# A change to a kernel

A Trainium2 kernel in Tile for eight cores. Each change is traced through the code before it is run; then its result is given, and at the end why.

## The inputs

From the reference program:

~~~python
kernel_name = 'mk_flamingo_gated_d1_seqx_r2_b7317b'
~~~

The reference program's inputs, by name, type and shape, before any split over the cores:

~~~text
x: bfloat16 [16, 224, 512]
ctx_1024: bfloat16 [16, 750, 512]
ctxb_2048x32: bfloat16 [16, 750, 32]
g_xattn: bfloat16 [1]
g_ffn: bfloat16 [1]
L0_xattn_Wq: bfloat16 [512, 512]
L0_xattn_bq: bfloat16 [512]
L0_xattn_Wk: bfloat16 [512, 512]
L0_xattn_bk: bfloat16 [512]
L0_xattn_Wv: bfloat16 [512, 512]
L0_xattn_bv: bfloat16 [512]
L0_xattn_Wo: bfloat16 [512, 512]
L0_xattn_bo: bfloat16 [512]
L0_ffn_router_w: bfloat16 [512, 16]
L0_ffn_wg_r: bfloat16 [16, 512, 128]
L0_ffn_wu_r: bfloat16 [16, 512, 128]
L0_ffn_wd_r: bfloat16 [16, 128, 512]
L0_ffn_wg_s: bfloat16 [2, 512, 256]
L0_ffn_wu_s: bfloat16 [2, 512, 256]
L0_ffn_wd_s: bfloat16 [2, 256, 512]
~~~

## The kernel

This version passes the check below. Parts that the changes do not touch are left out, as marked.

~~~python
import concourse.bass as bass
import concourse.tile as tile
from concourse import mybir
from concourse.masks import make_identity
F32 = mybir.dt.float32
F16 = mybir.dt.float16
BF16 = mybir.dt.bfloat16
I32 = mybir.dt.int32
U32 = mybir.dt.uint32
ALU = mybir.AluOpType
ACT = mybir.ActivationFunctionType
AX = mybir.AxisListType
SCALE = 1.0 / 32.0 ** 0.5
SAFE = 64.0
SAFE2 = (SAFE / SCALE) ** 2
NE = 16
KP = 125
def input_shard_spec():
    b = ("core_a", "core_b", "hbm")
    return {
        "x": (b, None, None),
        "ctx_1024": (b, None, None),
        "ctxb_2048x32": (b, None, None),
    }
def rstd_newton(nc, pool, var, rstd, shape, tag):
    v = pool.tile(shape, F32, name="nv" + tag)
    yi = pool.tile(shape, I32, name="nyi" + tag)
    a = pool.tile(shape, F32, name="na" + tag)
    y = pool.tile(shape, F32, name="ny" + tag)
# ... lines 30 to 38 left out
PB = 10
WARM = 9
TS = 64
TSH = 6
NV = 6
NT = NE + NV
NS = NT * TS
NC = NS // 128
NG = (NT + 3) // 4
def kernel(tc, ins, outs):
# ... lines 49 to 53 left out
    with es:
        cp = es.enter_context(tc.sbuf_pool(name="const", bufs=1))
        wk = es.enter_context(tc.sbuf_pool(name="work", bufs=2))
        es2 = ExitStack()
        ap_ = es2.enter_context(tc.sbuf_pool(name="attn", bufs=1))
        dp = es.enter_context(tc.tile_pool(name="dram", bufs=1, space=bass.MemoryType.DRAM))
        pp = es.enter_context(tc.psum_pool(name="psA", bufs=1))
        x_sb = ap_.tile([112, 4, 512], BF16, name="x_sb")
        en_sb = ap_.tile([KP, 12, 32], BF16, name="en_sb")
        bt = cp.tile([12, 128], BF16, name="bt")
        bo_bc = ap_.tile([112, 512], BF16, name="bo_bc")
        g_sb = cp.tile([128, 2], BF16, name="g_sb")
        wq = ap_.tile([128, 4, 512], BF16, name="wq")
        wkk = ap_.tile([128, 4, 512], BF16, name="wkk")
        wv = ap_.tile([128, 4, 512], BF16, name="wv")
        wo = cp.tile([128, 4, 512], BF16, name="wo")
        rw = cp.tile([128, 4, 16], BF16, name="rw")
        wgs = cp.tile([128, 2, 4, 256], BF16, name="wgs")
        wus = cp.tile([128, 2, 4, 256], BF16, name="wus")
        wds = cp.tile([128, 4, 512], BF16, name="wds")
        wgr = cp.tile([128, 16, 4, 128], BF16, name="wgr")
        wur = cp.tile([128, 16, 4, 128], BF16, name="wur")
        wdr = cp.tile([128, 16, 512], BF16, name="wdr")
        def ctx_tile(b):
            return ap_.tile([KP, 6, 512], BF16, name="ctx_sb", tag="ctx")
        def load_ctx(b, t):
            for h in range(2):
                nc.sync.dma_start(out=t[:, 3 * h : 3 * h + 3, :], in_=ctx[b].rearrange("(p k) d -> p k d", k=6)[:, 3 * h : 3 * h + 3, :])
        def load_x(b):
            nc.sync.dma_start(out=x_sb[:, 2 * b : 2 * b + 2, :], in_=x[b].rearrange("(i p) d -> p i d", p=112))
        ctx_sb = [ctx_tile(0), None]
        def load_en(b):
            nc.sync.dma_start(out=en_sb[:, b * 6 : b * 6 + 6, :], in_=en[b].rearrange("(p k) d -> p k d", k=6))
# ... lines 87 to 112 left out
        wz = cp.tile([128, 128], BF16, name="wz")
        nc.vector.memset(wz[:], 0.0)
        idf = cp.tile([128, 128], F32, name="idf")
        make_identity(nc, idf[:])
        idb = cp.tile([128, 128], BF16, name="idb")
        idh = cp.tile([128, 128], F16, name="idh")
        ones_b = cp.tile([128, 32], BF16, name="ones_b")
        nc.vector.memset(ones_b[:], 1.0)
        ones_f = cp.tile([2, 128], F32, name="ones_f")
        nc.vector.memset(ones_f[:], 1.0)
        hm = cp.tile([128, 4], BF16, name="hm")
# ... lines 124 to 126 left out
        hmf = cp.tile([128, 4], F32, name="hmf")
        nc.vector.tensor_copy(hmf[:], hm[:])
        io_ri = cp.tile([112, 112], I32, name="io_ri")
        nc.gpsimd.iota(io_ri[:], pattern=[[1, 112]], base=0, channel_multiplier=0)
        io_ci = cp.tile([112, 1], I32, name="io_ci")
        nc.gpsimd.iota(io_ci[:], pattern=[[0, 1]], base=0, channel_multiplier=1)
        io_r = cp.tile([112, 112], F32, name="io_r")
        io_c = cp.tile([112, 1], F32, name="io_c")
        tri = cp.tile([112, 112], BF16, name="tri")
        onesm = cp.tile([112, 112], BF16, name="onesm")
        u64 = cp.tile([16, 16], BF16, name="u64")
        u1 = cp.tile([16, 16], BF16, name="u1")
        def route_consts():
            nc.vector.tensor_copy(io_r[:], io_ri[:])
            nc.vector.tensor_copy(io_c[:], io_ci[:])
            nc.vector.memset(onesm[:], 1.0)
            nc.vector.tensor_scalar(tri[:], io_r[:], io_c[:], None, op0=ALU.is_gt)
            nc.vector.tensor_scalar(u64[:], io_r[0:16, 0:16], io_c[0:16], float(TS), op0=ALU.is_gt, op1=ALU.mult)
            nc.vector.tensor_scalar(u1[:], io_r[0:16, 0:16], io_c[0:16], None, op0=ALU.is_ge)
        tg = cp.tile([128, 2], F32, name="tg")
        xnT = ap_.tile([128, 4, 448], F16, name="xnT")
        qT = ap_.tile([128, 4, 448], F16, name="qT")
        kT = ap_.tile([128, 4, 2, 6, 128], F16, name="kT")
        v_sb = ap_.tile([KP, 12, 512], BF16, name="v_sb")
        oT = cp.tile([128, 4, 448], F16, name="oT")
        gate_bc = ap_.tile([128, 2, 750], F16, name="gate_bc")
        bs = ap_.tile([112, 512], F32, name="bs")
        xb = cp.tile([112, 4, 512], F32, name="xb")
        x2 = xb
        xn2T = cp.tile([128, 4, 448], F16, name="xn2T")
        bcol = cp.tile([128, 12], F32, name="bcol")
        flag_i = cp.tile([1, 1], I32, name="flag_i")
        xs_d = [dp.tile([NS, 512], F16, name=f"xs_d{b}") for b in range(1)]
        y_d = [dp.tile([NS, 512], BF16, name=f"y_d{b}") for b in range(1)]
        posu = [cp.tile([112, 4], U32, name=f"posu{b}") for b in range(1)]
        expi = [cp.tile([1, NV], I32, name=f"expi{b}") for b in range(1)]
        w2s = cp.tile([112, 2, 2], F32, name="w2s")
        combT_d = dp.tile([16, 224], F16, name="combT_d")
        comb1 = [None]
        zt = ap_.tile([128, 512], F16, name="zt")
        nc.gpsimd.memset(zt[:], 0.0)
        mx = cp.tile([128, 12], F32, name="mx")
# ... lines 169 to 171 left out
        def mmt(shape, dt, name):
            return pp.tile(shape, dt, name=name, tag="mm", bufs=2)
        def sct():
            return pp.tile([128, 2, 512], F32, name="sc", tag="sc", bufs=3)
        def scv(shape, dt, name):
            return pp.tile(shape, dt, name=name, tag="sc", bufs=3)
        gh = wk.tile([KP, 12], F32, name="gh", bufs=1)
        def gate1(b):
            bb = slice(b * 6, b * 6 + 6)
            es_ = wk.tile([KP, 6], F32, name="es_")
            em = wk.tile([KP, 1], F32, name="em")
            nc.vector.tensor_reduce(es_[:], en_sb[:, bb, :], axis=AX.X, op=ALU.add, apply_absolute_value=True)
            nc.vector.tensor_reduce(em[:], es_[:], axis=AX.X, op=ALU.max)
            return es_, em
        def gate1t(em):
            emt = mmt([1, KP], F32, "emt")
            nc.tensor.transpose(emt[:], em[:], idf[0:KP, 0:KP])
            return emt
        def gate2(b, es_, emt):
            em1 = wk.tile([1, 1], F32, name="em1")
            nc.vector.tensor_reduce(em1[:], emt[:], axis=AX.X, op=ALU.max)
            nc.vector.tensor_scalar(em1[:], em1[:], 32e-8, None, op0=ALU.add)
            nc.vector.reciprocal(em1[:], em1[:])
            emb = mmt([KP, 1], F32, "emb")
            nc.tensor.matmul(emb[:], lhsT=ones_f[0:1, 0:KP], rhs=em1[:], start=True, stop=True)
            gt = wk.tile([KP, 6], F32, name="gt")
            nc.vector.tensor_scalar(gt[:], es_[:], emb[:], 0.1, op0=ALU.mult, op1=ALU.is_gt)
            nc.vector.tensor_scalar(gh[:, b * 6 : b * 6 + 6], gt[:], 0.9, 0.1, op0=ALU.mult, op1=ALU.add)
            gw = ap_.tile([KP, 6, 128], F16, name="gw", tag="gw")
            nc.gpsimd.tensor_copy(gw[:], gh[:, b * 6 : b * 6 + 6].unsqueeze(2).to_broadcast([KP, 6, 128]))
            return gw
        def gate3(b, gw):
            for c in range(2):
                gp = mmt([128, 3, KP], F32, "gp")
                for j in range(3):
                    nc.tensor.matmul(gp[:, j, :], lhsT=gw[:, c * 3 + j, :], rhs=idh[0:KP, 0:KP], start=True, stop=True)
                nc.scalar.activation(gate_bc[:, b, c * 375 : c * 375 + 375], gp[:].rearrange("p a c -> p (a c)"), ACT.Copy)
        def ln1a(b):
            mv = wk.tile([112, 2, 2], F32, name="mv", bufs=1)
            for i in range(2):
                st = wk.tile([112, 6], F32, name="st")
                nc.vector.bn_stats(st[:], x_sb[:, 2 * b + i, :])
                nc.vector.bn_aggr(mv[:, i, :], st[:])
            return mv
        def ln1b(b, mv):
            rs = wk.tile([112, 2, 1], F32, name="rs", bufs=1)
            rstd_newton(nc, wk, mv[:, :, 1:2], rs[:], [112, 2, 1], "1")
            xns = []
            for i in range(2):
                xn = wk.tile([112, 512], F16, name="xn")
                nc.vector.tensor_scalar(xn[:], x_sb[:, 2 * b + i, :], mv[:, i, 0:1], rs[:, i, :], op0=ALU.subtract, op1=ALU.mult)
                xns.append(xn)
            return xns
        def ln1_t(b, xns):
            for i in range(2):
                t = 2 * b + i
                tp = mmt([128, 4, 112], F16, "tp")
                for k in range(4):
                    nc.tensor.transpose(tp[:, k, :], xns[i][:].rearrange("p (a k) -> p k a", k=4)[:, k, :], idh[0:112, 0:112])
                nc.scalar.activation(xnT[:, :, t * 112 : t * 112 + 112], tp[:], ACT.Copy)
        def qproj(b):
            for d2 in range(2):
                qp = mmt([128, 2, 224], F32, "qp")
                for j in range(2):
                    for k in range(4):
                        d = d2 * 2 + j
                        nc.tensor.matmul(qp[:, j, :], lhsT=wq[:, k, d * 128 : d * 128 + 128], rhs=xnT[:, k, b * 224 : b * 224 + 224], start=(k == 0), stop=(k == 3))
                for j in range(2):
                    d = d2 * 2 + j
                    nc.vector.tensor_scalar(qT[:, d, b * 224 : b * 224 + 224], qp[:, j, :], bcol[:, d : d + 1], None, op0=ALU.add)
        ctxT = {}
        def ctx_transpose(b, kts):
            if b not in ctxT:
                ctxT[b] = ap_.tile([128, 4, 750], BF16, name="ctxT", tag="ctxT")
            for kt in kts:
                tp = mmt([128, 4, 128], BF16, "tpc")
                for k in range(4):
                    nc.tensor.transpose(tp[:, k, 0:KP], ctx_sb[b][:, kt, :].rearrange("p (a k) -> p k a", k=4)[:, k, :], idb[0:KP, 0:KP])
                dst = ctxT[b][:, :, kt * KP : kt * KP + KP]
                if b == 0 and kt not in (3, 4):
                    nc.scalar.activation(dst, tp[:, :, 0:KP], ACT.Copy)
                else:
                    nc.vector.tensor_copy(dst, tp[:, :, 0:KP])
# ... lines 255 to 267 left out
        def vproj(b, kts):
            for kt in kts:
                vp = mmt([KP, 512], F32, "vp")
                for k in range(4):
                    nc.tensor.matmul(vp[:], lhsT=ctxT[b][:, k, kt * KP : kt * KP + KP], rhs=wv[:, k, :], start=(k == 0), stop=(k == 3))
                if kt == kts[-1]:
                    nc.scalar.activation(v_sb[:, b * 6 + kt, :], vp[:], ACT.Copy)
                else:
                    nc.vector.tensor_copy(v_sb[:, b * 6 + kt, :], vp[:])
        pt = {}
        def scores(b, d, half):
            units = [(0, 0), (0, 1), (1, 0)] if half == 0 else [(1, 1), (2, 0), (2, 1)]
            scs = [sct() for _ in units]
            def mm(u, kk, hh):
                kp_, hp = units[u]
                h, kt = hp * 2 + hh, kp_ * 2 + kk
                nc.tensor.matmul(
                    scs[u][:, hh, kk * 224 : kk * 224 + 224],
                    lhsT=kT[32 * h : 32 * h + 32, d, b, kt, :], rhs=qT[32 * h : 32 * h + 32, d, b * 224 : b * 224 + 224],
                    start=True, stop=True,
                )
            for kk in range(2):
                for u in range(2):
                    for hh in range(2):
                        mm(u, kk, hh)
            for kk in range(2):
                for hh in range(2):
                    mm(2, kk, hh)
            for u, (kp_, hp) in enumerate(units):
                p = ap_.tile([128, 2, 448], BF16, name="p", tag="p", bufs=PB)
                nc.scalar.activation(p[:], scs[u][:, :, 0:448], ACT.Exp, scale=SCALE)
                pt[(b, d, kp_, hp)] = p
            if (b, d) == (1, 3):
                return
            hp = half
            ps = ap_.tile([128, 2, 448], BF16, name="ps", tag="ps", bufs=4)
            nc.gpsimd.tensor_tensor(ps[:], pt[(b, d, 0, hp)][:], pt[(b, d, 1, hp)][:], op=ALU.add)
            pt[(b, d, hp)] = ps
        def pv(b, d):
            acc = mmt([128, 2, 224], F32, "acc")
            def val(kts, hs):
                for kt in kts:
                    for h in hs:
                        p = pt[(b, d, kt // 2, h // 2)]
                        nc.tensor.matmul(
                            acc[32 * h : 32 * h + 32, 0, :], lhsT=v_sb[:, b * 6 + kt, d * 128 + h * 32 : d * 128 + h * 32 + 32],
                            rhs=p[0:KP, h % 2, (kt % 2) * 224 : (kt % 2) * 224 + 224],
                            start=(kt == 0), stop=(kt == 5), skip_group_check=True, tile_position=(0, 32 * h),
                        )
            def den(src, hs, last):
                for kk in range(2):
                    for h in hs:
                        p = pt[(b, d, h // 2)] if src == 3 else pt[(b, d, src, h // 2)]
                        nc.tensor.matmul(
                            acc[32 * h : 32 * h + 32, 1, :], lhsT=ones_b[0:KP, :], rhs=p[0:KP, h % 2, kk * 224 : kk * 224 + 224],
                            start=False, stop=(last and kk == 1), skip_group_check=True, tile_position=(0, 32 * h),
                        )
            if (b, d) == (1, 3):
                val(range(4), range(4))
                den(0, range(4), False)
                den(1, range(4), False)
                val((4, 5), (0, 1))
                den(2, (0, 1), True)
                den(2, (2, 3), True)
                val((4, 5), (2, 3))
            else:
                val(range(6), range(4))
                den(2, range(4), False)
                den(3, range(4), True)
            r = wk.tile([128, 224], F32, name="r")
            nc.scalar.activation(r[:], acc[:, 1, :], ACT.Ln)
            nc.scalar.activation(r[:], r[:], ACT.Exp, scale=-1.0)
            nc.vector.tensor_tensor(oT[:, d, b * 224 : b * 224 + 224], acc[:, 0, :], r[:], op=ALU.mult)
        def norms_sq(b):
            qs = ap_.tile([128, 4, 224], BF16, name="qsq")
            nc.gpsimd.tensor_tensor(qs[:], qT[:, :, b * 224 : b * 224 + 224], qT[:, :, b * 224 : b * 224 + 224], op=ALU.mult)
            return qs
        ksqs = {}
        def ksq_(b, d):
            ks = ap_.tile([128, 6, 128], BF16, name="ksq", bufs=3)
            nc.gpsimd.tensor_tensor(ks[:], kT[:, d, b], kT[:, d, b], op=ALU.mult)
            ksqs[(b, d)] = ks
        def norms(b, ds, qs=None):
            nk = mmt([128, 20, 4], F32, "nk")
            for i, d in enumerate(ds):
                for j in range(6):
                    nc.tensor.matmul(nk[:, i * 6 + j, :], lhsT=ksqs[(b, d)][:, j, :], rhs=hm[:], start=True, stop=True)
            if qs is not None:
                for d in range(4):
                    for i in range(2):
                        nc.tensor.matmul(nk[0:112, 12 + d * 2 + i, :], lhsT=qs[:, d, i * 112 : i * 112 + 112], rhs=hm[:], start=True, stop=True)
                nc.vector.tensor_reduce(mx[0:112, b : b + 1], nk[0:112, 12:20, :].rearrange("p a b -> p (a b)"), axis=AX.X, op=ALU.max)
            nc.vector.tensor_reduce(mx[:, 4 + 2 * b + ds[0] // 2 : 5 + 2 * b + ds[0] // 2], nk[:, 0:12, :].rearrange("p a b -> p (a b)"), axis=AX.X, op=ALU.max)
        def bound():
            m1 = wk.tile([128, 2], F32, name="m1", bufs=1)
# ... lines 363 to 367 left out
            m2 = wk.tile([1, 2], F32, name="m2", bufs=1)
            nc.vector.tensor_reduce(m2[:], mxt[:], axis=AX.X, op=ALU.max)
            m3 = wk.tile([1, 1], F32, name="m3", bufs=1)
# ... lines 371 to 373 left out
        bvw = ap_.tile([128, 4, 112], BF16, name="bvw")
        def bias_pre():
            for d in range(4):
                nc.gpsimd.tensor_copy(bvw[:, d, :], bcol[:, 8 + d : 9 + d].to_broadcast([128, 112]))
        def bias_out():
            bp = mmt([112, 512], F32, "bp")
            for d in range(4):
                nc.tensor.matmul(bp[:], lhsT=bvw[:, d, :], rhs=wo[:, d, :], start=(d == 0), stop=(d == 3))
            nc.vector.tensor_tensor(bs[:], bp[:], bo_bc[:], op=ALU.add)
            nc.vector.tensor_scalar(bs[:], bs[:], tg[0:112, 0:1], None, op0=ALU.mult)
        def set_xb(ts):
            for t in ts:
                nc.gpsimd.tensor_tensor(xb[:, t, :], x_sb[:, t, :], bs[:], op=ALU.add)
        def oproj(b, mv2, psf):
            for i in range(2):
                t = b * 2 + i
                op2 = psf([112, 512], F32, "op2")
                for d in range(4):
                    nc.tensor.matmul(op2[:], lhsT=oT[:, d, t * 112 : t * 112 + 112], rhs=wo[:, d, :], start=(d == 0), stop=(d == 3))
                nc.vector.scalar_tensor_tensor(x2[:, t, :], in0=op2[:], scalar=tg[0:112, 0:1], in1=xb[:, t, :], op0=ALU.mult, op1=ALU.add)
                st2 = wk.tile([112, 6], F32, name="st2")
                nc.vector.bn_stats(st2[:], x2[:, t, :])
                nc.vector.bn_aggr(mv2[:, i, :], st2[:])
        def ln2(b, psf):
            mv2 = wk.tile([112, 2, 2], F32, name="mv2")
            rs2 = wk.tile([112, 2, 1], F32, name="rs2")
            oproj(b, mv2, psf)
            rstd_newton(nc, wk, mv2[:, :, 1:2], rs2[:], [112, 2, 1], "2")
            xns = []
            for i in range(2):
                t = b * 2 + i
                xn = wk.tile([112, 512], F16, name="xn2", bufs=4)
                nc.vector.tensor_scalar(xn[:], x2[:, t, :], mv2[:, i, 0:1], rs2[:, i, :], op0=ALU.subtract, op1=ALU.mult)
                xns.append(xn)
            return xns
        def ln2_t(b, xns, psf, act):
            for i in range(2):
                t = b * 2 + i
                tp = psf([128, 4, 112], F16, "tp2")
                for k in range(4):
                    nc.tensor.transpose(tp[:, k, :], xns[i][:].rearrange("p (a k) -> p k a", k=4)[:, k, :], idh[0:112, 0:112])
                if act:
                    nc.scalar.activation(xn2T[:, :, t * 112 : t * 112 + 112], tp[:], ACT.Copy)
                else:
                    nc.vector.tensor_copy(xn2T[:, :, t * 112 : t * 112 + 112], tp[:])
        def router(b, psf):
            lp = psf([112, 2, 16], F32, "lp")
            for i in range(2):
                t = b * 2 + i
                for k in range(4):
                    nc.tensor.matmul(lp[:, i, :], lhsT=xn2T[:, k, t * 112 : t * 112 + 112], rhs=rw[:, k, :], start=(k == 0), stop=(k == 3))
            lg = wk.tile([112, 2, 16], F32, name="lg")
            nc.vector.tensor_copy(lg[:], lp[:])
            t8 = wk.tile([112, 2, 8], F32, name="t8")
            i8 = wk.tile([112, 2, 8], U32, name="i8")
            nm2 = wk.tile([112, 2, 1], F32, name="nm2")
            ee = wk.tile([112, 2, 16], F32, name="ee")
            zz = wk.tile([112, 2], F32, name="zz")
            e2 = wk.tile([112, 2, 2], F32, name="e2")
            for i in range(2):
                nc.vector.max(t8[:, i, :], lg[:, i, :])
                nc.vector.max_index(i8[:, i, :], t8[:, i, :], lg[:, i, :])
            nc.vector.tensor_scalar(nm2[:], t8[:, :, 0:1], -1.0, None, op0=ALU.mult)
            for i in range(2):
                nc.scalar.activation(ee[:, i, :], lg[:, i, :], ACT.Exp, bias=nm2[:, i, :], accum_out=zz[:, i : i + 1])
                nc.scalar.activation(e2[:, i, :], t8[:, i, 0:2], ACT.Exp, bias=nm2[:, i, :])
            sm = wk.tile([112, 2], F32, name="sm2")
            nc.vector.tensor_reduce(sm[:], e2[:], axis=AX.X, op=ALU.add)
            nc.vector.scalar_tensor_tensor(sm[:], in0=zz[:], scalar=1e-9, in1=sm[:], op0=ALU.mult, op1=ALU.add)
            nc.vector.reciprocal(sm[:], sm[:])
            fi = wk.tile([112, 2, 2], F32, name="fi")
            nc.vector.tensor_copy(fi[:], i8[:, :, 0:2])
            if b == 1:
                w2 = wk.tile([112, 2, 2], F32, name="w2")
                nc.vector.tensor_tensor(w2[:], e2[:], sm[:].unsqueeze(2).to_broadcast([112, 2, 2]), op=ALU.mult)
                comb = wk.tile([112, 2, 16], F32, name="comb")
                c2 = wk.tile([112, 2, 16], F32, name="c2")
                for i in range(2):
                    nc.vector.tensor_scalar(comb[:, i, :], io_r[:, 0:16], fi[:, i, 0:1], w2[:, i, 0:1], op0=ALU.is_equal, op1=ALU.mult)
                    nc.vector.tensor_scalar(c2[:, i, :], io_r[:, 0:16], fi[:, i, 1:2], w2[:, i, 1:2], op0=ALU.is_equal, op1=ALU.mult)
                nc.vector.tensor_tensor(comb[:], comb[:], c2[:], op=ALU.add)
                return comb
            nc.vector.scalar_tensor_tensor(
                w2s[:], in0=e2[:], scalar=tg[0:112, 1:2], in1=sm[:].unsqueeze(2).to_broadcast([112, 2, 2]), op0=ALU.mult, op1=ALU.mult
            )
            oh = wk.tile([112, 2, 2, 16], BF16, name="oh")
            nc.vector.tensor_tensor(
                oh[:].rearrange("p i k e -> p (i k) e"), io_r[:, 0:16].unsqueeze(1).to_broadcast([112, 4, 16]),
                fi[:].rearrange("p i k -> p (i k)").unsqueeze(2).to_broadcast([112, 4, 16]), op=ALU.is_equal,
            )
            m = wk.tile([112, 2, 16], BF16, name="m")
            nc.vector.tensor_tensor(m[:], oh[:, :, 0, :], oh[:, :, 1, :], op=ALU.add)
            return oh, m, fi
        def route2(b, m, psf):
            ct = psf([16, 112], F32, "ct")
            for i in range(2):
                nc.tensor.matmul(ct[:], lhsT=m[:, i, :], rhs=onesm[:], start=(i == 0), stop=(i == 1))
            ti = wk.tile([16, 112], I32, name="ti")
            nc.vector.tensor_scalar(ti[:], ct[:], float(TS - 1), None, op0=ALU.add)
            nc.vector.tensor_scalar(ti[:], ti[:], TSH, None, op0=ALU.logical_shift_right)
            tT = wk.tile([16, 112], BF16, name="tT")
            nc.vector.tensor_scalar(tT[:], ti[:], -1.0, 0.0, op0=ALU.add, op1=ALU.max)
            return tT
        def route3(b, oh, m, fi, tT, xns, psf):
            pr = psf([112, 4, 16], F32, "pr")
            nc.tensor.matmul(pr[:, 0, :], lhsT=tri[:], rhs=m[:, 0, :], start=True, stop=True)
            nc.tensor.matmul(pr[:, 1, :], lhsT=tri[:], rhs=m[:, 1, :], start=True, stop=False)
            nc.tensor.matmul(pr[:, 1, :], lhsT=onesm[:], rhs=m[:, 0, :], start=False, stop=True)
            nc.tensor.matmul(pr[:, 2, :], lhsT=tT[:], rhs=u64[:], start=True, stop=True)
            nc.tensor.matmul(pr[:, 3, :], lhsT=tT[:], rhs=u1[:], start=True, stop=True)
            tmp = wk.tile([112, 2, 2, 2, 16], F32, name="tmp")
            for k in range(2):
                nc.vector.tensor_tensor(tmp[:, 0, :, k, :], oh[:, :, k, :], pr[:, 0:2, :], op=ALU.mult)
            nc.vector.tensor_tensor(
                tmp[:, 1].rearrange("p i k e -> p (i k) e"), oh[:].rearrange("p i k e -> p (i k) e"), pr[:, 2, :].unsqueeze(1).to_broadcast([112, 4, 16]), op=ALU.mult
            )
            pf = wk.tile([112, 2, 4], F32, name="pf")
            nc.vector.tensor_reduce(pf[:].rearrange("p a j -> p (a j)"), tmp[:].rearrange("p a i k e -> p (a i k) e"), axis=AX.X, op=ALU.add)
            r_, q_ = pf[:, 0, :], pf[:, 1, :]
            d_ = wk.tile([112, 4], F32, name="d_")
            nc.vector.tensor_scalar(q_, q_, float((NE - 1) * TS), None, op0=ALU.add)
            nc.vector.scalar_tensor_tensor(d_[:], in0=fi[:].rearrange("p i k -> p (i k)"), scalar=float(TS), in1=q_, op0=ALU.mult, op1=ALU.subtract)
            nc.vector.scalar_tensor_tensor(d_[:], in0=r_, scalar=float(TS), in1=d_[:], op0=ALU.is_lt, op1=ALU.mult)
            nc.vector.tensor_tensor(q_, q_, r_, op=ALU.add)
            nc.vector.tensor_tensor(posu[b][:], q_, d_[:], op=ALU.add)
            ins_ = []
            for i in range(2):
                for k in range(2):
                    j = 2 * i + k
                    r = nc.gpsimd.indirect_dma_start(
                        out=xs_d[b][:, :], out_offset=bass.IndirectOffsetOnAxis(ap=posu[b][:, j : j + 1], axis=0), in_=xns[i][:], in_offset=None
                    )
                    for p_ in ins_:
                        tc.declare_no_dep(r.ins, p_.ins, reason="each scatter writes rows of its own")
                    ins_.append(r)
            ec = wk.tile([1, NV, 16], F32, name="ec")
            nc.vector.tensor_tensor(
                ec[:], pr[0:1, 3, :].unsqueeze(1).to_broadcast([1, NV, 16]), io_r[0:1, 0:NV].unsqueeze(2).to_broadcast([1, NV, 16]), op=ALU.is_le
            )
            ef = wk.tile([1, NV], F32, name="ef")
            nc.vector.tensor_reduce(ef[:], ec[:], axis=AX.X, op=ALU.add)
            nc.vector.tensor_scalar(expi[b][:], ef[:], float(NE - 1), None, op0=ALU.min)
        def router2(b, comb, psf):
            cT = psf([16, 2, 112], F32, "cT")
            for i in range(2):
                nc.tensor.transpose(cT[:, i, :], comb[:, i, :], idf[0:112, 0:112])
            cs = wk.tile([16, 224], F16, name="cs")
            nc.vector.tensor_copy(cs[:], cT[:].rearrange("p a b -> p (a b)"))
            nc.sync.dma_start(out=combT_d[:, :], in_=cs[:])
            nc.sync.dma_start(out=comb1[0][:], in_=combT_d[:, :].partition_broadcast(128))
        with tc.manual_schedule(engines={mybir.EngineType.PE, mybir.EngineType.DVE, mybir.EngineType.Activation}):
            wps = scv([128, 512], F32, "wps")
            def warm(n):
                for i in range(n):
                    nc.tensor.matmul(wps[:, 0:128], lhsT=wz[:], rhs=wz[:], start=True, stop=True)
            warm(4 * WARM)
            nc.scalar.activation(tg[:], g_sb[:], ACT.Tanh)
            nc.scalar.preload_act_table_set("natural_log_exp_and_others")
            nc.vector.tensor_copy(idb[:], idf[:])
# ... lines 533 to 535 left out
            mv0 = ln1a(0)
            warm(20)
            gw0 = gate2(0, es0, emt0)
            xn0 = ln1b(0, mv0)
            ctx_transpose(0, range(3))
            warm(6)
            gate3(0, gw0)
            ctx_transpose(0, range(3, 6))
            btp = mmt([128, 12], BF16, "btp")
            nc.tensor.transpose(btp[:], bt[:], idb[0:12, 0:12])
            nc.vector.tensor_copy(bcol[:], btp[:])
# ... lines 547 to 572 left out
        with tc.manual_schedule(engines={mybir.EngineType.PE}):
# ... lines 574 to 602 left out
            kproj(1, 3)
            xn2_0 = ln2(0, mmt)
            pv(1, 0)
            scores(1, 2, 0)
            norms(1, [0, 1], qs1)
            pv(1, 1)
            scores(1, 2, 1)
            ln2_t(0, xn2_0, mmt, False)
            oh0, m0_, fi0 = router(0, mmt)
            norms(1, [2, 3])
            scores(1, 3, 0)
            tT0 = route2(0, m0_, mmt)
            bound()
            pv(1, 2)
            scores(1, 3, 1)
            route3(0, oh0, m0_, fi0, tT0, xn2_0, mmt)
            pv(1, 3)
        flag = nc.values_load(flag_i[0:1, 0:1], min_val=0, max_val=1)
        with tc.If(flag > 0):
            with tc.sbuf_pool(name="fb", bufs=1) as fp:
                with tc.For_i(0, 4, 1) as dd, tc.For_i(0, 2, 1) as bb, tc.For_i(0, 2, 1) as qq:
                    qd = fp.tile([128, 112], F16, name="qd")
                    nc.vector.tensor_copy(qd[:], qT[:, bass.ds(dd, 1), bass.ds(bb * 224 + qq * 112, 112)].rearrange("p a t -> p (a t)"))
                    of = fp.tile([128, 112], F32, name="of")
                    for j in range(4):
                        qm = fp.tile([128, 112], F16, name="qm")
                        nc.vector.tensor_scalar(qm[:], qd[:], hmf[:, j : j + 1], None, op0=ALU.mult)
                        sp = sct()
                        for c in range(2):
                            nc.tensor.matmul(
                                sp[0:112, c, 0:384], lhsT=qm[:],
                                rhs=kT[:, bass.ds(dd, 1), bass.ds(bb, 1), 3 * c : 3 * c + 3, :].rearrange("p a b k c -> p (a b k c)"),
                                start=True, stop=True,
                            )
                        spv = sp[0:112, :, 0:384].rearrange("p c (k n) -> p c k n", n=128)[:, :, :, 0:KP]
                        nm = fp.tile([112, 1], F32, name="nm")
                        nc.vector.tensor_reduce(nm[:], spv, axis=AX.XYZ, op=ALU.max)
                        nc.vector.tensor_scalar(nm[:], nm[:], -SCALE, None, op0=ALU.mult)
                        pe = fp.tile([112, 2, 3, KP], F32, name="pe")
                        sm = fp.tile([112, 1], F32, name="sm")
                        nc.scalar.activation(pe[:], spv, ACT.Exp, bias=nm[:], scale=SCALE, accum_out=sm[:])
                        nc.vector.reciprocal(sm[:], sm[:])
                        pn = fp.tile([112, 750], F16, name="pn")
                        nc.vector.tensor_scalar(pn[:], pe[:].rearrange("p a k c -> p (a k c)"), sm[:], None, op0=ALU.mult)
                        ptp = scv([KP, 6, 112], F16, "ptp")
                        for kt in range(6):
                            nc.tensor.transpose(ptp[:, kt, :], pn[:, kt * KP : kt * KP + KP], idh[0:112, 0:112])
                        pts = fp.tile([KP, 6, 112], F16, name="pts")
                        nc.vector.tensor_copy(pts[:], ptp[:])
                        op_ = mmt([128, 112], F32, "op_")
                        for kt in range(6):
                            nc.tensor.matmul(
                                op_[:], lhsT=v_sb[:, bass.ds(bb * 6 + kt, 1), bass.ds(dd * 128, 128)].rearrange("p a c -> p (a c)"), rhs=pts[:, kt, :],
                                start=(kt == 0), stop=(kt == 5),
                            )
                        if j == 0:
                            nc.vector.tensor_scalar(of[:], op_[:], hmf[:, j : j + 1], None, op0=ALU.mult)
                        else:
                            nc.vector.scalar_tensor_tensor(of[:], in0=op_[:], scalar=hmf[:, j : j + 1], in1=of[:], op0=ALU.mult, op1=ALU.add)
                    nc.vector.tensor_copy(oT[:, bass.ds(dd, 1), bass.ds(bb * 224 + qq * 112, 112)].rearrange("p a t -> p (a t)"), of[:])
                set_xb(range(2))
                xf = ln2(0, mmt)
                ln2_t(0, xf, mmt, False)
                ohf, mf, ff = router(0, mmt)
                route3(0, ohf, mf, ff, route2(0, mf, mmt), xf, mmt)
        es2.close()
        with tc.sbuf_pool(name="ffn", bufs=1, reuse_waits="tile") as fpool:
            every = [fpool.tile([112, 8, 512], BF16, name=f"every{t}") for t in range(4)]
            chunks = []
            for c in range(4):
                n, m = c // 2, (c % 2) * 128
                chunks.append((lambda k, n=n, m=m: wgs[:, n, k, m : m + 128], lambda k, n=n, m=m: wus[:, n, k, m : m + 128], wds[:, c, :], None))
            comb1[0] = fpool.tile([128, 16, 224], F16, name="comb1")
            for e in range(NE):
                chunks.append((lambda k, e=e: wgr[:, e, k, :], lambda k, e=e: wur[:, e, k, :], wdr[:, e, :], e))
            class Ffn:
                def __init__(self, t0, nt, nc_=1):
                    self.nc_ = nc_
                    self.t0, self.nt, self.b = t0, nt, t0 // 2
                    self.g = 4 // nt
                    self.pend = []
                    self.accs = None
                    self.nd = 0
                def down(self):
                    if self.accs is None:
                        self.accs = [mmt([112, 512], F32, "ac") for i in range(self.nc_)]
                    h, cs_ = self.pend.pop(0)
                    for c in range(self.nc_):
                        self.part(c, h, cs_)
                    self.nd += 1
                def part(self, c, h, cs_):
                    w = 512 // self.nc_
                    for j, ci in enumerate(cs_):
                        nc.tensor.matmul(
                            self.accs[c][:, 0:w], lhsT=h[:, j, :], rhs=chunks[ci][2][:, c * w : c * w + w],
                            start=(ci == 0), stop=(ci == 19),
                        )
                def grp(self, gi, lag=2):
                    c0, g, b = gi * self.g, self.g, self.b
                    n = self.nt * 112
                    xs = slice(self.t0 * 112, self.t0 * 112 + n)
                    cs0 = (self.t0 % 2) * 112
                    gu = sct()
                    for w in range(2):
                        for j in range(g):
                            for k in range(4):
                                nc.tensor.matmul(gu[:, w, j * n : j * n + n], lhsT=chunks[c0 + j][w](k), rhs=xn2T[:, k, xs], start=(k == 0), stop=(k == 3))
                    sg = fpool.tile([128, g, n], F16, name="sg", tag="sg", bufs=4)
                    nc.scalar.activation(sg[:].rearrange("p a c -> p (a c)"), gu[:, 0, 0:448], ACT.Silu)
                    h = fpool.tile([128, g, n], F16, name="h", tag="h", bufs=6)
                    e = chunks[c0][3]
                    s2 = sg
                    if e is not None:
                        s2 = fpool.tile([128, g, n], F16, name="s2", tag="s2", bufs=4)
                        nc.vector.tensor_tensor(s2[:], sg[:], comb1[0][:, e : e + g, cs0 : cs0 + n], op=ALU.mult)
                    nc.vector.tensor_tensor(h[:].rearrange("p a c -> p (a c)"), gu[:, 1, 0:448], s2[:].rearrange("p a c -> p (a c)"), op=ALU.mult)
                    self.pend.append((h, [c0 + j for j in range(g)]))
                    if len(self.pend) > lag:
                        self.down()
                def finish(self):
                    while self.pend:
                        self.down()
                    mines = []
                    for i in range(self.nt):
                        t = self.t0 + i
                        mine = fpool.tile([112, 512], BF16, name=f"mine{t}")
                        nc.vector.scalar_tensor_tensor(mine[:], in0=self.accs[i][:], scalar=tg[0:112, 1:2], in1=x2[:, t, :], op0=ALU.mult, op1=ALU.add)
                        mines.append((t, mine))
                    return mines
                def finish_halves(self, cc):
                    t = self.t0
                    hs, self.pend = self.pend, []
                    mine = [fpool.tile([112, 256], BF16, name=f"mineh{c}") for c in range(2)]
# ... lines 736 to 743 left out
            class Shared:
                def __init__(self, b):
                    self.b = b
                    self.pend = []
                    self.accs = None
                    self.nd = 0
                def down(self):
                    if self.accs is None:
                        self.accs = [mmt([112, 512], F32, "ac") for i in range(2)]
                    h, cs_ = self.pend.pop(0)
                    for i in range(2):
                        for j, ci in enumerate(cs_):
                            nc.tensor.matmul(
                                self.accs[i][:], lhsT=h[:, j, i * 112 : i * 112 + 112], rhs=chunks[ci][2],
                                start=(self.nd == 0 and j == 0), stop=(self.nd == 1 and j == 1),
                            )
                    self.nd += 1
                def grp(self, gi):
                    c0, xs = gi * 2, slice(self.b * 224, self.b * 224 + 224)
                    gu = sct()
                    for w in range(2):
                        for j in range(2):
                            for k in range(4):
                                nc.tensor.matmul(gu[:, w, j * 224 : j * 224 + 224], lhsT=chunks[c0 + j][w](k), rhs=xn2T[:, k, xs], start=(k == 0), stop=(k == 3))
                    sg = fpool.tile([128, 448], F16, name="sg", tag="sg", bufs=4)
                    nc.scalar.activation(sg[:], gu[:, 0, 0:448], ACT.Silu)
                    h = fpool.tile([128, 2, 224], F16, name="h", tag="h", bufs=6)
                    nc.vector.tensor_tensor(h[:].rearrange("p a c -> p (a c)"), gu[:, 1, 0:448], sg[:], op=ALU.mult)
                    self.pend.append((h, [c0, c0 + 1]))
            class Sparse:
                def __init__(self, b):
                    self.b = b
                    self.xs = fpool.tile([128, NC, 512], F16, name="xs", tag="xs", bufs=1)
                    self.xsT = fpool.tile([128, 4, NS], F16, name="xsT", tag="xsT", bufs=1)
                    self.pend = []
                    self.nd = 0
                    v = xs_d[b][:, :].rearrange("(c p) d -> p c d", p=128)
                    for c0 in range(0, NC, 4):
                        c1 = min(NC, c0 + 4)
                        nc.sync.dma_start(out=self.xs[:, c0:c1, :], in_=v[:, c0:c1, :])
                    self.wov = fpool.tile([128, NV, 3, 512], BF16, name="wov", tag="wov", bufs=1)
                    for j in range(NV):
# ... lines 786 to 792 left out
                def gw_(self, w, t, k):
                    if t < NE:
                        return (wgr, wur)[w][:, t, k, :]
                    return self.wov[:, t - NE, w, k * 128 : k * 128 + 128]
                def dw_(self, t):
                    return wdr[:, t, :] if t < NE else self.wov[:, t - NE, 2, :]
                def tr(self, g):
                    cs_ = [c for c in (2 * g, 2 * g + 1) if c < NC]
                    tp = scv([128, 2, 1024], F16, "tpx")
                    for j, c in enumerate(cs_):
                        for k in range(4):
                            nc.tensor.transpose(tp[:, j, k * 128 : k * 128 + 128], self.xs[:, c, :].rearrange("p (a k) -> p k a", k=4)[:, k, :], idh[:])
                    n = len(cs_)
                    dst = self.xsT[:, :, cs_[0] * 128 : cs_[0] * 128 + n * 128].rearrange("p k (j s) -> p j k s", j=n)
                    src = tp[:, 0:n, 0:512].rearrange("p j (k s) -> p j k s", k=4)
                    if g % 2 == 0:
                        nc.scalar.activation(dst, src, ACT.Copy)
                    else:
                        nc.vector.tensor_copy(dst, src)
                def grp(self, g):
                    ts = [t for t in range(4 * g, 4 * g + 4) if t < NT]
                    n = len(ts) * TS
                    gu = sct()
                    for j, t in enumerate(ts):
                        for w in range(2):
                            for k in range(4):
                                nc.tensor.matmul(
                                    gu[:, w, j * TS : j * TS + TS], lhsT=self.gw_(w, t, k), rhs=self.xsT[:, k, t * TS : t * TS + TS], start=(k == 0), stop=(k == 3)
                                )
                        self.y(1 if len(ts) == 4 else 2)
                    sg = fpool.tile([128, 448], F16, name="sg", tag="sg", bufs=4)
                    nc.scalar.activation(sg[:, 0:n], gu[:, 0, 0:n], ACT.Silu)
                    h = fpool.tile([128, 2, 224], F16, name="h", tag="h", bufs=6)
                    hv = h[:].rearrange("p a c -> p (a c)")
                    nc.vector.tensor_tensor(hv[:, 0:n], gu[:, 1, 0:n], sg[:, 0:n], op=ALU.mult)
                    self.pend += [(hv[:, j // 2 * 128 : j // 2 * 128 + 128], t) for j, t in enumerate(ts)]
                def y(self, n):
                    for _ in range(n):
# ... lines 831 to 834 left out
                        if j == 0:
                            self.ys = fpool.tile([128, 512], BF16, name="ys", tag="ys", bufs=6)
# ... lines 837 to 846 left out
                def combine(self):
                    b = self.b
                    ygs = []
                    for i in range(2):
                        for k in range(2):
                            yg = fpool.tile([112, 512], BF16, name=f"yg{i}{k}")
# ... lines 853 to 857 left out
                    for i in range(2):
                        for k in range(2):
                            t = 2 * b + i
                            nc.vector.scalar_tensor_tensor(x2[:, t, :], in0=ygs[2 * i + k][:], scalar=w2s[:, i, k : k + 1], in1=x2[:, t, :], op0=ALU.mult, op1=ALU.add)
            def add_shared(sh):
                for i in range(2):
                    t = 2 * sh.b + i
                    nc.vector.scalar_tensor_tensor(x2[:, t, :], in0=sh.accs[i][:], scalar=tg[0:112, 1:2], in1=x2[:, t, :], op0=ALU.mult, op1=ALU.add)
            def final(b, sh=None):
                mines = []
                for i in range(2):
                    t = 2 * b + i
                    mine = fpool.tile([112, 512], BF16, name=f"mine{t}")
                    if sh is None:
                        nc.vector.tensor_copy(mine[:], x2[:, t, :])
                    else:
                        nc.vector.scalar_tensor_tensor(mine[:], in0=sh.accs[i][:], scalar=tg[0:112, 1:2], in1=x2[:, t, :], op0=ALU.mult, op1=ALU.add)
                    mines.append((t, mine))
                return mines
            def outv(t):
                return out.rearrange("(r b) (i p) d -> b i p r d", b=2, p=112)[t // 2, t % 2]
            def send(cc, sem, ev, mine, dst):
                inc = cc.remote_dma_broadcast_einops(ev, mine, remote_sem=sem, repeat="R p c -> S p R c")
                cc.wait_inc(sem, inc, acquire=[ev])
                nc.sync.dma_start(out=dst, in_=ev)
            with tc.manual_schedule(engines={mybir.EngineType.PE, mybir.EngineType.Pool}):
                s0, f2, f3 = Shared(0), Ffn(2, 1), Ffn(3, 1, 2)
                s0.grp(0)
                xn2_1 = ln2(1, scv)
                p0 = Sparse(0)
                s0.grp(1)
                s0.down()
                s0.down()
                add_shared(s0)
                p0.tr(0)
                p0.tr(1)
                ln2_t(1, xn2_1, scv, True)
                cb1 = router(1, scv)
                p0.grp(0)
                p0.tr(2)
                p0.grp(1)
                p0.tr(3)
                p0.grp(2)
                router2(1, cb1, scv)
                p0.tr(4)
                for g in range(3, NG):
                    p0.grp(g)
                    if g + 2 < NG:
                        p0.tr(g + 2)
                p0.y(2)
                f2.grp(0, 9)
                p0.y(3)
                f2.grp(1, 9)
                p0.y(3)
                p0.combine()
                m0 = final(0)
                for gi in range(2, 5):
                    f2.grp(gi)
                with tc.collective(replica_groups=[list(range(8))], shared_outs=[ev[:] for ev in every], sems=5) as cc:
                    for t, mine in m0:
# ... lines 918 to 925 left out
~~~

## The check

Each version is built for the chip and then run in the instruction-level simulator with its race detector on. The run must end, and the outputs must be finite and agree with the reference within bounds. A version can fail by a data race, a semaphore race, a deadlock, NaN or inf, wrong values, a read of memory that it has not written, or a refusal by the build. The simulator fills memory that was never written with NaN and refuses most reads of bytes that still belong to an earlier tile. Tile gives a tile its slot at its first write; tiles of one tag take their slots in the order in which the code first writes them, while other ready work may be reordered; a deadlock over slots is found when the kernel is built.

## Change 1, to the kernel above

~~~diff
--- before.py
+++ after.py
@@ -175,6 +175,10 @@
             return pp.tile([128, 2, 512], F32, name="sc", tag="sc", bufs=3)
         def scv(shape, dt, name):
             return pp.tile(shape, dt, name=name, tag="sc", bufs=3)
+        def warm(n):
+            wps = mmt([128, 512], F32, "wps")
+            for i in range(n):
+                nc.tensor.matmul(wps[:, 0:128], lhsT=wz[:], rhs=wz[:], start=True, stop=True)
         gh = wk.tile([KP, 12], F32, name="gh", bufs=1)
         def gate1(b):
             bb = slice(b * 6, b * 6 + 6)
@@ -429,23 +433,34 @@
             nm2 = wk.tile([112, 2, 1], F32, name="nm2")
             ee = wk.tile([112, 2, 16], F32, name="ee")
             zz = wk.tile([112, 2], F32, name="zz")
-            e2 = wk.tile([112, 2, 2], F32, name="e2")
+            e2 = wk.tile([112, 2, 2], F32, name="e2")[:]
             for i in range(2):
                 nc.vector.max(t8[:, i, :], lg[:, i, :])
                 nc.vector.max_index(i8[:, i, :], t8[:, i, :], lg[:, i, :])
             nc.vector.tensor_scalar(nm2[:], t8[:, :, 0:1], -1.0, None, op0=ALU.mult)
-            for i in range(2):
+            if b == 1:
+                dl = wk.tile([112, 2, 18], F32, name="dl")
+                ex = wk.tile([112, 2, 18], F32, name="ex")
+                nc.vector.tensor_tensor(dl[:, :, 0:16], lg[:], t8[:, :, 0:1].to_broadcast([112, 2, 16]), op=ALU.subtract)
+                nc.vector.tensor_tensor(dl[:, :, 16:18], t8[:, :, 0:2], t8[:, :, 0:1].to_broadcast([112, 2, 2]), op=ALU.subtract)
+                nc.scalar.activation(dl[:], dl[:], ACT.Tanh, scale=0.5)
+                nc.vector.tensor_scalar(ex[:], dl[:], -1.0, 1.0, op0=ALU.mult, op1=ALU.add)
+                nc.vector.reciprocal(ex[:], ex[:])
+                nc.vector.scalar_tensor_tensor(ex[:], in0=dl[:], scalar=1.0, in1=ex[:], op0=ALU.add, op1=ALU.mult)
+                e2 = ex[:, :, 16:18]
+                nc.vector.tensor_reduce(zz[:], ex[:, :, 0:16], axis=AX.X, op=ALU.add)
+            for i in range(2) if b == 0 else ():
                 nc.scalar.activation(ee[:, i, :], lg[:, i, :], ACT.Exp, bias=nm2[:, i, :], accum_out=zz[:, i : i + 1])
                 nc.scalar.activation(e2[:, i, :], t8[:, i, 0:2], ACT.Exp, bias=nm2[:, i, :])
             sm = wk.tile([112, 2], F32, name="sm2")
-            nc.vector.tensor_reduce(sm[:], e2[:], axis=AX.X, op=ALU.add)
+            nc.vector.tensor_reduce(sm[:], e2, axis=AX.X, op=ALU.add)
             nc.vector.scalar_tensor_tensor(sm[:], in0=zz[:], scalar=1e-9, in1=sm[:], op0=ALU.mult, op1=ALU.add)
             nc.vector.reciprocal(sm[:], sm[:])
             fi = wk.tile([112, 2, 2], F32, name="fi")
             nc.vector.tensor_copy(fi[:], i8[:, :, 0:2])
             if b == 1:
                 w2 = wk.tile([112, 2, 2], F32, name="w2")
-                nc.vector.tensor_tensor(w2[:], e2[:], sm[:].unsqueeze(2).to_broadcast([112, 2, 2]), op=ALU.mult)
+                nc.vector.tensor_tensor(w2[:], e2, sm[:].unsqueeze(2).to_broadcast([112, 2, 2]), op=ALU.mult)
                 comb = wk.tile([112, 2, 16], F32, name="comb")
                 c2 = wk.tile([112, 2, 16], F32, name="c2")
                 for i in range(2):
@@ -454,7 +469,7 @@
                 nc.vector.tensor_tensor(comb[:], comb[:], c2[:], op=ALU.add)
                 return comb
             nc.vector.scalar_tensor_tensor(
-                w2s[:], in0=e2[:], scalar=tg[0:112, 1:2], in1=sm[:].unsqueeze(2).to_broadcast([112, 2, 2]), op0=ALU.mult, op1=ALU.mult
+                w2s[:], in0=e2, scalar=tg[0:112, 1:2], in1=sm[:].unsqueeze(2).to_broadcast([112, 2, 2]), op0=ALU.mult, op1=ALU.mult
             )
             oh = wk.tile([112, 2, 2, 16], BF16, name="oh")
             nc.vector.tensor_tensor(
@@ -521,11 +536,12 @@
             nc.vector.tensor_copy(cs[:], cT[:].rearrange("p a b -> p (a b)"))
             nc.sync.dma_start(out=combT_d[:, :], in_=cs[:])
             nc.sync.dma_start(out=comb1[0][:], in_=combT_d[:, :].partition_broadcast(128))
+        def shared0(gu):
+            for w, ws in enumerate((wgs, wus)):
+                for j in range(2):
+                    for k in range(4):
+                        nc.tensor.matmul(gu[:, w, j * 224 : j * 224 + 224], lhsT=ws[:, 0, k, j * 128 : j * 128 + 128], rhs=xn2T[:, k, 0:224], start=(k == 0), stop=(k == 3))
         with tc.manual_schedule(engines={mybir.EngineType.PE, mybir.EngineType.DVE, mybir.EngineType.Activation}):
-            wps = scv([128, 512], F32, "wps")
-            def warm(n):
-                for i in range(n):
-                    nc.tensor.matmul(wps[:, 0:128], lhsT=wz[:], rhs=wz[:], start=True, stop=True)
             warm(4 * WARM)
             nc.scalar.activation(tg[:], g_sb[:], ACT.Tanh)
             nc.scalar.preload_act_table_set("natural_log_exp_and_others")
@@ -616,7 +632,10 @@
             pv(1, 2)
             scores(1, 3, 1)
             route3(0, oh0, m0_, fi0, tT0, xn2_0, mmt)
+            warm(6)
             pv(1, 3)
+            gu0 = sct()
+            shared0(gu0)
         flag = nc.values_load(flag_i[0:1, 0:1], min_val=0, max_val=1)
         with tc.If(flag > 0):
             with tc.sbuf_pool(name="fb", bufs=1) as fp:
@@ -665,6 +684,7 @@
                 ln2_t(0, xf, mmt, False)
                 ohf, mf, ff = router(0, mmt)
                 route3(0, ohf, mf, ff, route2(0, mf, mmt), xf, mmt)
+                shared0(gu0)
         es2.close()
         with tc.sbuf_pool(name="ffn", bufs=1, reuse_waits="tile") as fpool:
             every = [fpool.tile([112, 8, 512], BF16, name=f"every{t}") for t in range(4)]
@@ -758,13 +778,14 @@
                                 start=(self.nd == 0 and j == 0), stop=(self.nd == 1 and j == 1),
                             )
                     self.nd += 1
-                def grp(self, gi):
+                def grp(self, gi, gu=None):
                     c0, xs = gi * 2, slice(self.b * 224, self.b * 224 + 224)
-                    gu = sct()
-                    for w in range(2):
-                        for j in range(2):
-                            for k in range(4):
-                                nc.tensor.matmul(gu[:, w, j * 224 : j * 224 + 224], lhsT=chunks[c0 + j][w](k), rhs=xn2T[:, k, xs], start=(k == 0), stop=(k == 3))
+                    if gu is None:
+                        gu = sct()
+                        for w in range(2):
+                            for j in range(2):
+                                for k in range(4):
+                                    nc.tensor.matmul(gu[:, w, j * 224 : j * 224 + 224], lhsT=chunks[c0 + j][w](k), rhs=xn2T[:, k, xs], start=(k == 0), stop=(k == 3))
                     sg = fpool.tile([128, 448], F16, name="sg", tag="sg", bufs=4)
                     nc.scalar.activation(sg[:], gu[:, 0, 0:448], ACT.Silu)
                     h = fpool.tile([128, 2, 224], F16, name="h", tag="h", bufs=6)
@@ -882,18 +903,19 @@
                 nc.sync.dma_start(out=dst, in_=ev)
             with tc.manual_schedule(engines={mybir.EngineType.PE, mybir.EngineType.Pool}):
                 s0, f2, f3 = Shared(0), Ffn(2, 1), Ffn(3, 1, 2)
-                s0.grp(0)
+                nc.scalar.preload_act_table_set("silu_and_others")
                 xn2_1 = ln2(1, scv)
+                s0.grp(0, gu0)
                 p0 = Sparse(0)
                 s0.grp(1)
                 s0.down()
                 s0.down()
-                add_shared(s0)
                 p0.tr(0)
                 p0.tr(1)
+                p0.grp(0)
                 ln2_t(1, xn2_1, scv, True)
+                add_shared(s0)
                 cb1 = router(1, scv)
-                p0.grp(0)
                 p0.tr(2)
                 p0.grp(1)
                 p0.tr(3)
~~~

### Trace

1. Hunks in order.
   - `warm` becomes a kernel-level function that takes a new `wps` from `mmt` (PSUM tag `mm`, 2 slots) on each call. The old single `wps` in tag `sc` goes away.
   - `router` turns `e2` into an access pattern. For `b == 1` it computes the exponentials through `ACT.Tanh` with new tiles `dl` and `ex`, `[112, 2, 18]` F32.
   - `w2` and `w2s` read `e2` without a second `[:]`.
   - `shared0(gu)` is added: 16 matmuls into a passed tile.
   - The PE-only block ahead of the `If` gains `warm(6)` before `pv(1, 3)`, then `gu0 = sct()` and `shared0(gu0)`.
   - The fallback `If` ends with another `shared0(gu0)`.
   - `Shared.grp` accepts a ready `gu`.
   - The last block gains a table preload, moves `s0.grp(0, gu0)` behind `ln2(1, scv)`, moves `p0.grp(0)` ahead of `ln2_t(1)`, and moves `add_shared(s0)` behind it.

2. PSUM space. `mm` tiles take at most 512 × 4 = 2048 bytes, one bank, times 2 slots. `sc` tiles are `[128, 2, 512]` F32, 4096 bytes, two banks, times 3. That is 2 + 6 = 8 banks, and the new `wps` in `mm` is exactly one bank.

3. Can the new `wps` tiles starve `mm`?
   - `warm(4 * WARM)` takes slot A: 36 matmuls and no reader, so it frees when PE finishes.
   - Lines 533 to 535 are left out. `emt0` is made there and stays live into `gate2`.
   - `warm(20)` then needs the slot that is not `emt0`'s, which no reader holds once the first warm is finished.
   - `gate2` reads `emt` on DVE before `emb` is written by PE. DVE's work before that, `ln1a(0)`, needs no later matmul.
   - `warm(6)` before `gate3` follows the `tpc` tiles. Their readers are copies issued in `ctx_transpose` itself and depend on nothing later on PE.
   - The later `warm(6)` sits between `pr` and `acc` of `pv(1, 3)`. It needs the slot of `pv(1, 2)`'s `acc`, freed by Ln, Exp and the multiply into `oT`. None of these waits on a later PE instruction.
   - Any `warm` call in the left-out lines cannot be judged here.

   No cycle appears in the printed order.

4. Are `wgs`, `wus` and `xn2T` written before `shared0` reads them? `load_late` is left out. However, none of the lines printed from `kproj(1, 3)` to the old `s0.grp(0)` loads `wgs` or `wus`. `Shared.__init__` loads nothing either. The old first read therefore likely already had its loads earlier in the program, above the new read. `xn2T[:, k, 0:224]` is written by `ln2_t(0, xn2_0, mmt, False)`, which is ahead of `shared0`.

5. Is `shared0` the same product? Chunks 0 and 1 have `n = 0` and `m = 0, 128`, giving `wgs[:, 0, k, 0:128]` and `[128:256]`. `shared0` uses `ws[:, 0, k, j * 128 : j * 128 + 128]`, with w=0 gate and w=1 up. Outputs are columns 0:224 and 224:448 of bank w. For j=1, `start=(k == 0)` clears the bits of the whole bank, as the Trainium skill's page on PSUM says. By then the j=0 group has done k=3 in PE program order, so its data survives, and nothing more accumulates onto it.

6. `gu0` holds one `sc` slot from before the `If` to `s0.grp(0, gu0)`; are two slots enough?
   - After `scores(1, 3, 1)`, the three `sc` tiles are freed by their Exp reads, which need nothing later on PE, so `gu0` gets a slot.
   - In the fallback each j writes `sp` and then `ptp`. `sp` ends with the Exp into `pe`; `ptp` ends with the copy into `pts`. Two slots carry the first trip (j=0), j=2 and j=3 alike, since slots come from a free pool.
   - `ln2(1, scv)` writes two `op2` tiles, each read by a DVE instruction that needs nothing later on PE than its own matmuls.

   The held slot closes no cycle.

7. Does the fallback leave `gu0` stale? It rewrites `oT`, x2 tiles 0 and 1 and `xn2T[..., 0:224]`. `shared0(gu0)` then comes after `ln2_t(0, xf, ...)`, with the same start flags, so it overwrites. Tile tracks the reads and writes of `xn2T` and `gu0`.

8. The tanh identity. `dl` holds d = logit − max ≤ 0, and `ACT.Tanh` with scale 0.5 gives t in [−1, 0]. `ex` is −t + 1, between 1 and 2, so the reciprocal is finite. Then (t + 1) · ex = (1 + t)/(1 − t) = e^d. At d = 0 it is 1; at large negative d it is 0.
   - For d = −10, t + 1 is about 9e-5. A few ulp near 1 give a relative error of the order of 1e-3 on a tiny weight.
   - `zz` sums columns 0:16 and enters only times 1e-9. `e2` is columns 16:18, `[112, 2, 2]`, as before.
   - `dl` is fully written in 0:16 and 16:18 before the Tanh.

9. Legality. All of these operands are F32 in SBUF starting at partition 0, so no two inputs start in different quadrants. In-place `dl` and `ex` use identical patterns. `for i in range(2) if b == 0 else ():` parses as a conditional iterable. For b=1, `ee` and the old `e2` tile are never written and so take no slot. `nm2` is written and unread, which leaves no reader short. `dl` and `ex` add 4 × 160 bytes per partition (144 each, padded to a multiple of 32). The total cannot be formed.

10. The preload. The set name `silu_and_others` is not in the list that the Trainium skill gives. It says that the back end puts a load before each activation that needs one, so the placement affects time only. Whether the builder knows the name cannot be settled by the printed lines.

11. Does moving `p0.grp(0)` ahead of `add_shared(s0)` deadlock on `mm`? The two `ac` tiles fill both slots until `add_shared` reads them.
   - In `p0.grp(0)`, `self.y(1)` runs four times. Lines 831 to 834 are left out, but `self.pend` is `[]` from `__init__` and grows only at the end of `grp`, so there is no h to multiply and these calls have no work.
   - `ln2_t(1, xn2_1, scv, True)` uses `sc`.
   - The first `y` with work comes no earlier than `p0.grp(1)`, after `add_shared`.

   The slots are free in time.

12. Inputs of the moved `p0.grp(0)`. Tiles 0 to 3 use `xsT` columns 0:256, that is chunks 0 and 1, written by `p0.tr(0)`, which precedes it. `wgr` and `wur` have no load between the new and the old place. The tag order of `sg` and `h` stays s0, s0, p0. In `sc` the gu now precedes the `tp2` tiles in PE order and in code alike. `add_shared` touches x2 tiles 0 and 1, while `ln2(1)` touched 2 and 3.

13. Weighing. The riskiest new access is `gu0`, carried across the `If` in one of three `sc` slots. It closes because the fallback rewrites it with `shared0(gu0)` and `s0.grp(0, gu0)` reads it last. The `mm` hold by `s0.accs` closes by the empty `pend`. Residual doubt lies in the table-set name and in the left-out lines. The forecast is that the version passes.

Verdict before the run: it passes the check (chance of passing: 83 in 100).

### Result

The version deadlocked.

~~~text
concourse.bass_interp.DeadlockException: Deadlock detected!
Tile sc_1788 (needed by I-1747, BassTileLoopBlock from kernel.py::642) is waiting for a slot of tag 'sc' (without tag= or offset=, a tile's tag is its name) of pool 'psA' (bufs=3); only 1 of that tag's slots is held (by sc_1711), but this control-flow block can't start until as many are free as its body uses.
If the tiles on a line above must be live at the same time, raise bufs= for their tag or give some of them another tag.
Core 0 deadlocked waiting for tile slot sc_1788 (space=PSUM, bytes=524288, tag=Some("sc_psA_106")) in instruction I-1747
Core 0, ins I-1916, InstMatmult from kernel.py::396 deadlocked waiting for instruction I-1910, InstTensorCopy from kernel.py::681 to complete in instruction I-1916
Core 0, ins I-1916, InstMatmult from kernel.py::396 deadlocked waiting for instruction I-1903, InstMatmult from kernel.py::673 to start in instruction I-1916
Core 0, ins I-1917, InstMatmult from kernel.py::396 deadlocked waiting for instruction I-1910, InstTensorCopy from kernel.py::681 to complete in instruction I-1917
Core 0, ins I-1917, InstMatmult from kernel.py::396 deadlocked waiting for instruction I-1916, InstMatmult from kernel.py::396 to start in instruction I-1917
Core 0, ins I-1917, InstMatmult from kernel.py::396 deadlocked waiting for instruction I-1903, InstMatmult from kernel.py::673 to start in instruction I-1917
Core 0, ins I-1918, InstMatmult from kernel.py::396 deadlocked waiting for instruction I-1917, InstMatmult from kernel.py::396 to start in instruction I-1918
Core 0, ins I-1919, InstMatmult f
~~~

## Trying a fix

The message says that `sc_1788`, needed by the loop block of line 642, waits for tag `sc`. Of three slots `sc_1711` holds one, yet the block starts only when as many are free as its body uses. The held tile is `gu0`: `gu0 = sct()` and `shared0(gu0)` write it before the `If`, and `s0.grp(0, gu0)` reads it afterwards. The body calls `sct()` and `scv(...)` for each of four `j`, eight tiles, so it evidently asks for all three slots. The lines naming 396, 673 and 681 follow from this; the last is cut. Step 6 counted slots trip by trip, but the block asks for them together before it starts. The body must use at most two. One `sp` and one `ptp`, made before the `j` loop, supply that and keep the early `shared0(gu0)`.

~~~diff
--- before.py
+++ after.py
@@ -644,8 +644,9 @@
                     nc.vector.tensor_copy(qd[:], qT[:, bass.ds(dd, 1), bass.ds(bb * 224 + qq * 112, 112)].rearrange("p a t -> p (a t)"))
                     of = fp.tile([128, 112], F32, name="of")
+                    sp = sct()
+                    ptp = scv([KP, 6, 112], F16, "ptp")
                     for j in range(4):
                         qm = fp.tile([128, 112], F16, name="qm")
                         nc.vector.tensor_scalar(qm[:], qd[:], hmf[:, j : j + 1], None, op0=ALU.mult)
-                        sp = sct()
                         for c in range(2):
                             nc.tensor.matmul(
@@ -664,5 +665,4 @@
                         pn = fp.tile([112, 750], F16, name="pn")
                         nc.vector.tensor_scalar(pn[:], pe[:].rearrange("p a k c -> p (a k c)"), sm[:], None, op0=ALU.mult)
-                        ptp = scv([KP, 6, 112], F16, "ptp")
                         for kt in range(6):
                             nc.tensor.transpose(ptp[:, kt, :], pn[:, kt * KP : kt * KP + KP], idh[0:112, 0:112])
~~~

The loop body now makes two `sc` tiles, and `gu0` is the third, so the block can start. Each `j` rewrites the same ranges of `sp` and `ptp` with fresh starts, after the Exp and the copy of the previous `j`, which Tile tracks. PSUM stays at eight banks. The rest of the `If` takes only `mm` tiles. The remaining risk is a later fault that this deadlock hid, in the reordered last block or its left-out lines. Chance of passing: 85 in 100.

The patched version passed the check.

The run confirms that a loop body with two `sc` tiles can start beside `gu0`, and that the build takes the set name `silu_and_others`; the patched version was not run on a chip. It does not show whether the fallback's arm was executed. The patch cures the fault and keeps the early `shared0(gu0)`. It gives up, in the fallback alone, the overlap of one `j`'s `sp` or `ptp` with the next's.

## Why change 1 failed

The deciding rule is in the message: a control-flow block cannot start until as many slots of a tag are free as its body uses. That many are asked for at its entry, not tile by tile. Before the change the loop body was the same, but the first `sc` tile of the shared expert was made inside `s0.grp(0)`, after the `If`, so no `sc` tile had to outlive the loop.

On a chip. The build stops while the instructions are being ordered, so no program exists and nothing reaches a chip.

The trace in hindsight. Step 6 asked the right question and closed it falsely: "Two slots carry the first trip (j=0), j=2 and j=3 alike, since slots come from a free pool". It counted the body's tiles one by one, as in straight-line code, and missed the demand at block entry. No printed line supported that for a dynamic loop.

Step 13 rightly named `gu0` across the `If` as the riskiest access, but closed it on who rewrites and who reads it, which says nothing of slots, and so forecast a pass. Step 7 settles only the values in `gu0`. The patched version still carries `gu0` across the `If`; only the body's demand on the tag differs.

To carry over. When a change keeps a tile live across a Tile loop or conditional whose body does not use that tile, count the tag's slots that the block's body uses as one demand at block entry, and check that this many remain besides the held tile.
